# A change to a kernel

A Trainium2 kernel in raw Bass. Each change is traced through the code before it is run; then its result is given, and at the end why.

## The inputs

From the reference program:

~~~python
kernel_name = 'mk_gnn_ffn_d1_gnn_r8_986ba8'
~~~

The reference program's inputs, by name, type and shape:

~~~text
x: float32 [1250, 768]
src: int32 [40000]
dst: int32 [40000]
L0_gnn_W1: float32 [768, 2048]
L0_gnn_att_src1: float32 [4, 512]
L0_gnn_att_dst1: float32 [4, 512]
L0_gnn_b1: float32 [2048]
L0_gnn_W2: float32 [2048, 768]
L0_gnn_att_src2: float32 [1, 768]
L0_gnn_att_dst2: float32 [1, 768]
L0_gnn_b2: float32 [768]
L0_ffn_Wqkv: float32 [768, 2304]
L0_ffn_Wproj: float32 [768, 768]
L0_ffn_Wrouter: float32 [768, 8]
L0_ffn_W1: float32 [8, 768, 384]
L0_ffn_W2: float32 [8, 384, 768]
L0_ffn_ln1_g: float32 [768]
L0_ffn_ln1_b: float32 [768]
L0_ffn_ln2_g: float32 [768]
L0_ffn_ln2_b: float32 [768]
~~~

## The kernel

This version passes the check below. Parts that the changes do not touch are left out, as marked.

~~~python
from contextlib import ExitStack
import numpy as np
import concourse.bass as bass
from concourse import mybir
DT = mybir.dt
F32, F16, BF16, I32, U16 = DT.float32, DT.float16, DT.bfloat16, DT.int32, DT.uint16
ALU = mybir.AluOpType
ACT = mybir.ActivationFunctionType
AX = mybir.AxisListType
P = 128
N = 1250
NT = -(-N // P)
NPAD = NT * P
LAST = N - (NT - 1) * P
D = 768
DC = D // P
HID, HEADS = 512, 4
HC = HID * HEADS // P
EDGES = 40000
FF, EXPERTS = 384, 8
FC = FF // P
# ... lines 22 to 28 left out
DHALF = D // 2
# ... lines 30 to 33 left out
def sbuf(nc, scope, name, shape, dtype):
    return scope.enter_context(nc.sbuf_tensor(name, shape, dtype))
def semaphore(nc, scope, name):
    sem = scope.enter_context(nc.semaphore(name))
    State.used.append(sem)
    return sem
# ... lines 40 to 43 left out
def load_nodes(eng, tile, dram, sem):
    full = (NT - 1) * P
    eng.dma_start(tile[:, 0:NT - 1, :], dram[0:full, :].rearrange("(t p) d -> p t d", p=P)).then_inc(sem, 16)
    eng.dma_start(tile[0:LAST, NT - 1, :], dram[full:N, :]).then_inc(sem, 16)
# ... lines 48 to 54 left out
def constants(nc, s):
    with ExitStack() as scope:
        zeroed = semaphore(nc, scope, "c_zeroed")
        ident_done = semaphore(nc, scope, "c_ident_done")
# ... lines 59 to 62 left out
            pool.wait_ge(zeroed, 1)
            pool.affine_select(out=s.ident[:, :], in_=s.ident[:, :], compare_op=ALU.not_equal, fill=1.0,
                               base=0, pattern=[[-1, P]], channel_multiplier=1).then_inc(ident_done, 1)
        @block.vector
        def _(dve):
            dve.memset(s.ones[:, :], 1.0)
            dve.memset(s.ones16[:, :], 1.0)
            dve.wait_ge(ident_done, 1)
# ... lines 71 to 77 stand in the diff
        sb = lambda name, shape, dtype: sbuf(nc, scope, f"{tag}_{name}", shape, dtype)
        sem = lambda name: semaphore(nc, scope, f"{tag}_{name}")
        stats = sb("stats", [P, NT, 2, 6], F32)
        moments = sb("moments", [P, NT, 2], F32)
        variance = sb("variance", [P, NT], F32)
        deviation = sb("deviation", [P, NT], F32)
        inverse = sb("inverse", [P, NT], F32)
        scratch = sb("scratch", [P, NT, D], F32) if twice else None
        affine = gain is not None
        if affine:
            gb = sb("gain_bias", [P, 2, DC], F32)
            shifted = sb("shifted", [P, 4, 512], F32)
        loaded = sem("loaded")
        kept = sem("kept")
        gb_loaded = sem("gb_loaded")
        pads_zeroed = sem("pads_zeroed")
        dve_step = sem("dve_step")
        variance_ready = sem("variance_ready")
        deviation_ready = sem("deviation_ready")
        normed = sem("normed")
        turned = sem("turned")
        shifted_ready = sem("shifted_ready")
        hi_ready = sem("hi_ready")
        lo_ready = sem("lo_ready")
        groups = [(c, g) for c in range(DC) for g in range(3)]
        width = [512, 512, NPAD - 1024]
        final = scratch if twice else out_norm
        passes = 2 if twice else 1
        block = scope.enter_context(nc.Block())
        @block.sync
# ... lines 108 to 116 stand in the diff
                sp.dma_start(keep[full:N, :], x[0:LAST, NT - 1, :]).then_inc(kept, 16)
                sp.wait_ge(kept, 32)
            if affine:
                with nc.allow_non_contiguous_dma(reason="one short vector per partition"):
                    sp.dma_start(gb[:, 0, :], gain.rearrange("(c p) -> p c", p=P)).then_inc(gb_loaded, 16)
                    sp.dma_start(gb[:, 1, :], bias.rearrange("(c p) -> p c", p=P)).then_inc(gb_loaded, 16)
        @block.vector
        def _(dve):
            steps = [0]
            def link(ins):
# ... lines 127 to 134 stand in the diff
                dst = out_norm if n == 0 else scratch
                for t in range(NT):
                    for half in range(2):
                        ins = dve.bn_stats(stats[:, t, half, :], src[:, t, half * DHALF:(half + 1) * DHALF])
                link(ins)
                for t in range(NT):
                    ins = dve.bn_aggr(moments[:, t, :], stats[:, t, :, :].rearrange("p a b -> p (a b)"))
                link(ins)
# ... lines 143 to 145 left out
                if keep is not None and n == 0:
                    dve.wait_ge(kept, 32)
                for t in range(NT):
                    ins = dve.tensor_scalar(dst[:, t, :], src[:, t, :], moments[:, t, 0:1], inverse[:, t:t + 1],
                                            ALU.subtract, ALU.mult)
                    if n == passes - 1:
                        ins.then_inc(normed, 1)
# ... lines 153 to 187 left out
        def _(pe):
            for n, (c, g) in enumerate(groups):
                pe.wait_ge(normed, min(4 * g + 4, NT))
                if n >= 4:
                    pe.wait_ge(lo_ready, n - 3)
                for t in range(4 * g, min(4 * g + 4, NT)):
                    ins = pe.transpose(s.ps[n % 4][:, (t % 4) * P:(t % 4 + 1) * P],
                                       final[:, t, c * P:(c + 1) * P], s.ident[:, :])
                ins.then_inc(turned, 1)
TILE_E = 125
GROUP = 10
TILES_E = EDGES // TILE_E
GROUPS_E = TILES_E // GROUP
# ... lines 201 to 207 stand in the diff
        sb = lambda name, shape, dtype: sbuf(nc, scope, f"e_{name}", shape, dtype)
        sem = lambda name: semaphore(nc, scope, f"e_{name}")
        src_i = sb("src_i", [P, 3, TILE_E], I32)
        dst_i = sb("dst_i", [P, 3, TILE_E], I32)
        part_i = sb("part_i", [P, 2, 3, TILE_E], I32)
        part_f = sb("part_f", [P, 3, 3, TILE_E], F32)
        extent = sb("extent", [P, 6], F32)
        least = sb("least", [1, GROUPS_E], F32)
# ... lines 216 to 219 left out
        base = sb("base", [P, GROUPS_E], F32)
        table = sb("table", [P, GROUPS_E, 4, GROUP], F32)
        inside = sb("inside", [P, GROUPS_E, GROUP], F32)
        mine = sb("mine", [P, 4, GROUP], F32)
        test = sb("test", [P, GROUP], F32)
        iota_i = sb("iota_i", [P, KEYS], I32)
        iota = sb("iota", [P, KEYS], F16)
        one_key = sb("one_key", [P, GROUP, KEYS], F16)
# ... lines 228 to 233 stand in the diff
        extent_ready = sem("extent_ready")
        extent_turned = sem("extent_turned")
        least_ready = sem("least_ready")
        base_turned = sem("base_turned")
        windows_ready = sem("windows_ready")
        group_step = sem("group_step")
        keys_made = sem("keys_made")
        key_onehots = sem("key_onehots")
# ... lines 242 to 248 left out
        piece_added = sem("piece_added")
        block = scope.enter_context(nc.Block())
        def first_banks(g):
            return (s.ps[6], s.ps[7]) if g % 2 == 0 else (s.ps[1], s.ps[5])
        @block.sync
        def _(sp):
            for dst_tile, dram in ((src_i, s.src), (dst_i, s.dst)):
                sp.dma_start(dst_tile[:, 0:2, :], dram[0:2 * P * TILE_E].rearrange("(a p e) -> p a e", a=2, e=TILE_E)
# ... lines 257 to 262 stand in the diff
            pool.wait_ge(keys_made, 1)
            for n in range(TILES_E):
                g, j = divmod(n, GROUP)
                if j not in POOL_TILES:
                    continue
                if n >= GROUP:
                    pool.wait_ge(first_used, n - GROUP + 1)
                pool.tensor_scalar(one_src[0:TILE_E, j, :], iota[0:TILE_E, 0:P], table[0:TILE_E, g, 1, j:j + 1], None,
                                   ALU.is_equal).then_inc(src_onehots, 1)
        @block.vector
        def _(dve):
            steps = [0]
            def link(ins):
# ... lines 276 to 281 stand in the diff
            dve.tensor_copy(iota[:, :], iota_i[:, :])
            dve.wait_ge(loaded, 64)
            for a, (_, k) in enumerate(chunks):
                dve.tensor_scalar(part_i[0:k, 0, a, :], src_i[0:k, a, :], 7, 6, ALU.logical_shift_right,
                                  ALU.logical_shift_left)
                dve.tensor_scalar(part_i[0:k, 1, a, :], src_i[0:k, a, :], P - 1, None, ALU.bitwise_and)
                ins = dve.tensor_copy(part_f[0:k, 2, a, :], dst_i[0:k, a, :])
# ... lines 289 to 411 left out
        def _(pe):
# ... lines 413 to 441 left out
            with pe.If(more > 0):
                visit = pe.alloc_register("e_pe_visit")
                pe.reg_mov(visit, 0)
                with pe.Fori(0, GROUPS_E) as g:
                    windows = pe.value_load(window_i[0:1, bass.ds(g, 1), 1], min_val=0, max_val=N // WIN)
                    with pe.If(windows > 0), pe.Fori(0, windows):
                        v = pe.snap(visit)
                        pe.wait_ge(piece_added, v + 1)
                        for j in range(GROUP):
                            pe.wait_ge(onehots_ready, v * GROUP + (j + 1))
                            for half in range(2):
                                ins = pe.matmul(s.ps[6 + half][:, 0:KEYS // 2], one_src[0:TILE_E, j, :],
                                                one_key[0:TILE_E, j, half * KEYS // 2:(half + 1) * KEYS // 2],
# ... lines 455 to 475 stand in the diff
        summed = sem("summed")
        hi_ready = sem("hi_ready")
        lo_ready = sem("lo_ready")
        block = scope.enter_context(nc.Block())
        @block.sync
        def _(sp):
# ... lines 482 to 489 stand in the diff
                    sp.dma_start(att[:, j % 2, i, :], vector[j:j + 1, :].to_broadcast([P, cols])
                                 ).then_inc(att_loaded[j % 2], 16)
        @block.scalar
        def _(act):
            def split(j):
                act.wait_ge(w_loaded, 16 * (j + 1))
                if j >= 2:
                    act.wait_ge(summed, NT * (j - 1))
                act.activation(w_hi[:, j % 2, :, :], w32[:, :, :], ACT.Copy, scale=WSCALE).then_inc(w_hi_ready, 1)
            split(0)
            for j in range(heads):
                if j + 1 < heads:
                    act.wait_ge(w_lo_ready, j + 1)
                    split(j + 1)
                for t in range(NT):
                    n = j * NT + t
                    act.wait_ge(summed, n + 1)
                    act.activation(h_hi[:, t, j * cols:(j + 1) * cols], s.ps[n % 4][:, 0:cols], ACT.Copy,
                                   scale=1 / WSCALE).then_inc(hi_ready, 1)
        @block.vector
        def _(dve):
            def split(j):
                dve.wait_ge(w_hi_ready, j + 1)
                dve.scalar_tensor_tensor(out=w_lo[:, j % 2, :, :], in0=w32[:, :, :], scalar=WSCALE,
# ... lines 514 to 516 left out
            for j in range(heads):
                if j + 1 < heads:
                    split(j + 1)
                dve.wait_ge(att_loaded[j % 2], 32 * (j // 2 + 1))
                for t in range(NT):
                    n = j * NT + t
                    dve.wait_ge(hi_ready, n + 1)
                    for i in range(2):
                        if n >= 1:
                            dve.wait_ge(lo_ready, n)
                        dve.tensor_tensor_reduce(out=product[:, i, :], in0=s.ps[n % 4][:, 0:cols],
                                                 in1=att[:, j % 2, i, :], scale=1 / WSCALE, scalar=0.0, op0=ALU.mult,
                                                 op1=ALU.add, accum_out=attention[:, t, i * heads + j:i * heads + j + 1])
                    dve.scalar_tensor_tensor(out=h_lo[:, t, j * cols:(j + 1) * cols], in0=s.ps[n % 4][:, 0:cols],
                                             scalar=1 / WSCALE, in1=h_hi[:, t, j * cols:(j + 1) * cols],
                                             op0=ALU.mult, op1=ALU.subtract).then_inc(lo_ready, 1)
        @block.tensor
        def _(pe):
            for j in range(heads):
                pe.wait_ge(w_lo_ready, j + 1)
                for t in range(NT):
# ... lines 538 to 540 left out
                    for k in range(kc):
                        ins = pair_product(pe, s.ps[n % 4][:, 0:cols], xt_hi[:, k, t * P:(t + 1) * P],
                                           xt_lo[:, k, t * P:(t + 1) * P], w_hi[:, j % 2, k, :],
                                           w_lo[:, j % 2, k, :], k == 0, k == kc - 1)
                    ins.then_inc(summed, 1)
def edge_maxima(nc, s, tag, heads, attention, source02, offsets, offsets_b=None):
    with ExitStack() as scope:
        sb = lambda name, shape, dtype: sbuf(nc, scope, f"{tag}_{name}", shape, dtype)
        sem = lambda name: semaphore(nc, scope, f"{tag}_{name}")
# ... lines 550 to 552 left out
        att_b = s.x1[:, :, :].rearrange("p t d -> p (t d)")[:, 0:heads * NPAD].rearrange("p (j n) -> p j n", j=heads)
        shifted = sb("shifted", [P, NPAD], F32)
        greatest = sb("greatest", [P, NT, heads], F32)
        maximum = sb("maximum", [P, NT, heads], F32)
# ... lines 557 to 572 left out
        spreads = [(j, g) for j in range(heads) for g in range(3)]
        block = scope.enter_context(nc.Block())
        @block.vector
        def _(dve):
# ... lines 577 to 585 left out
            link(dve.tensor_scalar(source02[:, :, 0:heads], attention[:, :, 0:heads], SLOPE, None, ALU.mult))
            dve.wait_ge(spread_copied, len(spreads))
            for t in range(NT):
                dve.wait_ge(mask_copied, t + 1)
                for j in range(heads):
# ... lines 591 to 596 left out
            dest = attention[:, :, heads:2 * heads]
# ... lines 598 to 601 left out
            dve.tensor_tensor(pairs[:, :, 0:heads, 0], dest, maximum[:, :, :], ALU.subtract)
            dve.scalar_tensor_tensor(out=pairs[:, :, 0:heads, 1], in0=dest, scalar=SLOPE, in1=maximum[:, :, :],
                                     op0=ALU.mult, op1=ALU.subtract).then_inc(rest_ready, 1)
        @block.tensor
        def _(pe):
            k = 2 * heads
            for t in range(NT):
                ins = pe.transpose(s.ps[t // 4][0:k, (t % 4) * P:(t % 4 + 1) * P], attention[:, t, 0:k], s.ident[:, :])
# ... lines 610 to 630 left out
            if offsets_b is not None:
# ... lines 632 to 638 left out
        def _(act):
            k = 2 * heads
# ... lines 641 to 660 left out
            if offsets_b is not None:
# ... lines 662 to 669 left out
class EdgeWeights:
    KP = NT // 2
    SLOTS = 4
    def __init__(self, nc, s, scope, tag, units, width, attention, source02, offsets, off_places, in_psum,
                 lo=None):
        self.in_psum = in_psum
        self.s, self.units, self.attention, self.source02 = s, units, attention, source02
        self.offsets, self.off_places = offsets, off_places
        self.steps = len(units) * self.KP
        self.hi = sbuf(nc, scope, f"{tag}_p_hi", [P, 2, NT, width], F16)
        self.lo = sbuf(nc, scope, f"{tag}_p_lo", [P, 2, NT, width], F16) if lo is None else lo
        self.work = sbuf(nc, scope, f"{tag}_work", [P, self.SLOTS, 2, width], F32)
        self.offsets_spread = semaphore(nc, scope, f"{tag}_offsets_spread")
        self.upper_ready = semaphore(nc, scope, f"{tag}_upper_ready")
        self.score_ready = semaphore(nc, scope, f"{tag}_score_ready")
        self.exp_ready = semaphore(nc, scope, f"{tag}_exp_ready")
        self.weight_ready = semaphore(nc, scope, f"{tag}_weight_ready")
        self.hi_ready = semaphore(nc, scope, f"{tag}_hi_ready")
        self.lo_ready = semaphore(nc, scope, f"{tag}_lo_ready")
    def place(self, n):
        u, q = divmod(n, self.KP)
# ... lines 691 to 700 left out
    def act_upper(self, act, n):
# ... lines 702 to 706 left out
        for i in range(2):
            act.activation(work[:, i, :], self.off_places(u)[0], ACT.Identity,
                           bias=self.attention[:, k + i, j:j + 1]).then_inc(self.upper_ready, 1)
# ... lines 710 to 736 left out
def aggregate_heads(nc, s, attention, source02, offsets, h_hi, h_lo, bias, scratch_hi, scratch_lo, ahead):
    units = [(j, block) for j in range(HEADS) for block in BLOCKS]
    HCC = HID // P
    chunks = len(units) * HCC
    with ExitStack() as scope:
        sb = lambda name, shape, dtype: sbuf(nc, scope, f"g1_{name}", shape, dtype)
        sem = lambda name: semaphore(nc, scope, f"g1_{name}")
# ... lines 744 to 746 left out
        spare = s.x1[:, :, :].rearrange("p t d -> p (t d)").bitcast(F16)[:, 0:2 * NT * 512]
        weights = EdgeWeights(nc, s, scope, "g1", units, 512, attention, source02, offsets, off_places,
# ... lines 749 to 751 left out
        expd = s.x1[:, :, :].rearrange("p t d -> p (t d)")[:, NT * 512:(NT + 2) * 512].rearrange("p (a w) -> p a w", a=2)
# ... lines 753 to 770 left out
        slot_after = {u * EdgeWeights.KP + due[i]: (u - 1) * HCC + i for u in range(1, len(units)) for i in range(HCC)}
# ... lines 772 to 774 left out
        def _(sp):
            ahead(sp)
            with nc.allow_non_contiguous_dma(reason="one short vector per partition"):
                sp.dma_start(b1[:, :], bias.rearrange("(c p) -> p c", p=P)).then_inc(b1_loaded, 16)
# ... lines 779 to 786 left out
        def _(act):
            def finish(slot):
                if 0 <= slot - 1 < chunks:
# ... lines 790 to 794 left out
                    act.activation(out_hi[:, n % 2, 0:w], value[:, n % 2, 0:w], ACT.Copy, bias=-1.0
                                   ).then_inc(out_hi_ready, 1)
                if slot < chunks:
# ... lines 798 to 801 left out
                    act.activation(expd[:, n % 2, 0:w], value[:, n % 2, 0:w], ACT.Exp, bias=b1[:, col:col + 1]
                                   ).then_inc(exp2_ready, 1)
                    act.wait_ge(exp2_ready, n + 1)
                    act.activation(value[:, n % 2, 0:w], value[:, n % 2, 0:w], ACT.Relu, bias=b1[:, col:col + 1]
# ... lines 806 to 861 left out
        def _(pe):
            weights.spread(pe, 0)
            weights.spread(pe, 1)
            for u, (j, (at, w)) in enumerate(units):
                pe.wait_ge(weights.lo_ready, EdgeWeights.KP * (u + 1))
# ... lines 867 to 875 left out
                for c in range(HCC):
# ... lines 877 to 880 left out
                    for k in range(NT):
                        ins = pair_product(pe, AGG[n % 3][:, 0:w], h_hi[:, k, cols], h_lo[:, k, cols],
# ... lines 883 to 885 left out
def load_w2(eng, w32, weights, q, sem):
    eng.dma_start(w32[:, q % W2_SLOTS, :], weights[q * P:(q + 1) * P, :]).then_inc(sem, 16)
def project_hidden(nc, s, weights, w32, w_loaded, att_src, att_dst, scratch_hi, scratch_lo, h_hi, h_lo, attention):
    with ExitStack() as scope:
        sb = lambda name, shape, dtype: sbuf(nc, scope, f"p2_{name}", shape, dtype)
        sem = lambda name: semaphore(nc, scope, f"p2_{name}")
        w_hi = sb("w_hi", [P, HC, D], F16)
        w_lo = sb("w_lo", [P, HC, D], F16)
        x_hi = sb("x_hi", [P, 2, HC, 256], F16)
        x_lo = sb("x_lo", [P, 2, HC, 256], F16)
        att = sb("att", [P, 2, D], F32)
        product = sb("product", [P, 2, DHALF], F32)
        halves = sb("halves", [P, NT, 2, 2], F32)
        x_loaded = [sem(f"x_loaded{i}") for i in range(2)]
# ... lines 900 to 909 left out
        def _(sp):
            for q in range(W2_SLOTS, HC):
                sp.wait_ge(w_lo_ready, q - W2_SLOTS + 1)
                load_w2(sp, w32, weights, q, w_loaded[q % W2_SLOTS])
        @block.gpsimd
        def _(pool):
            for i, vector in enumerate((att_src, att_dst)):
                pool.dma_start(att[:, i, :], vector[0:1, :].to_broadcast([P, D])).then_inc(att_loaded, 16)
            for b, (at, w) in enumerate(blocks):
                if b >= 2:
                    pool.wait_ge(summed, 4 * (b - 1))
                for tile, dram in ((x_hi, scratch_hi), (x_lo, scratch_lo)):
                    pool.dma_start(tile[:, b % 2, :, 0:w], dram[:, :, at:at + w].rearrange("c p n -> p c n")
                                   ).then_inc(x_loaded[b % 2], 16)
        @block.scalar
        def _(act):
            for q in range(HC):
                act.wait_ge(w_loaded[q % W2_SLOTS], 16 * (q // W2_SLOTS + 1))
                act.activation(w_hi[:, q, :], w32[:, q % W2_SLOTS, :], ACT.Copy, scale=WSCALE).then_inc(w_hi_ready, 1)
            for n in range(2 * NT):
# ... lines 930 to 932 left out
                act.activation(h_hi[0:r, t, cols], s.ps[n % 6][0:r, 0:DHALF], ACT.Copy, scale=1 / WSCALE
                               ).then_inc(hi_ready, 1)
        @block.vector
        def _(dve):
            for q in range(HC):
                dve.wait_ge(w_hi_ready, q + 1)
                dve.scalar_tensor_tensor(out=w_lo[:, q, :], in0=w32[:, q % W2_SLOTS, :], scalar=WSCALE,
                                         in1=w_hi[:, q, :], op0=ALU.mult, op1=ALU.subtract).then_inc(w_lo_ready, 1)
            dve.memset(h_hi[:, :, D:D + 2], 0.0)
            dve.memset(h_lo[:, :, D:D + 2], 0.0)
            dve.memset(h_hi[96:P, NT - 1, 0:D], 0.0)
            dve.memset(h_lo[96:P, NT - 1, 0:D], 0.0)
# ... lines 945 to 947 left out
            dve.memset(h_hi[:, :, D:D + 1], 1.0)
            for n in range(2 * NT):
# ... lines 950 to 958 left out
                dve.scalar_tensor_tensor(out=h_lo[0:r, t, cols], in0=s.ps[n % 6][0:r, 0:DHALF], scalar=1 / WSCALE,
                                         in1=h_hi[0:r, t, cols], op0=ALU.mult, op1=ALU.subtract).then_inc(lo_ready, 1)
            dve.wait_ge(lo_ready, 2 * NT)
            dve.tensor_tensor(attention[:, :, 0:2], halves[:, :, :, 0], halves[:, :, :, 1], ALU.add)
        @block.tensor
        def _(pe):
            for b in range(2):
                pe.wait_ge(x_loaded[b], 32)
# ... lines 967 to 976 left out
            for n in range(6, 2 * NT):
# ... lines 978 to 980 left out
                pe.wait_ge(x_loaded[b % 2], 32 * (b // 2 + 1))
# ... lines 982 to 987 left out
def aggregate_nodes(nc, s, attention, source02, offsets_b, h_hi, h_lo, x_dram, bias, x1):
    units = [(0, (at, min(256, N - at))) for at in range(0, N, 256)]
    with ExitStack() as scope:
        sb = lambda name, shape, dtype: sbuf(nc, scope, f"g2_{name}", shape, dtype)
        sem = lambda name: semaphore(nc, scope, f"g2_{name}")
# ... lines 993 to 995 left out
        weights = EdgeWeights(nc, s, scope, "g2", units, 256, attention, source02, None, off_places, False)
        b2 = sb("b2", [P, D], F32)
        inverse = sb("inverse", [P, NT], F32)
        loaded = sem("loaded")
        pads_zeroed = sem("pads_zeroed")
# ... lines 1001 to 1006 left out
        def _(sp):
            sp.dma_start(b2[:, :], bias.rearrange("(a d) -> a d", a=1).to_broadcast([P, D])).then_inc(loaded, 16)
            sp.wait_ge(pads_zeroed, 1)
            load_nodes(sp, x1, x_dram, loaded)
# ... lines 1011 to 1020 left out
        def _(dve):
            def finish(t):
# ... lines 1023 to 1027 left out
                for half, bank in ((0, lead), (1, tail)):
                    cols = slice(half * DHALF, (half + 1) * DHALF)
                    dve.scalar_tensor_tensor(out=x1[0:r, t, cols], in0=bank[0:r, 0:DHALF],
                                             scalar=inverse[0:r, t:t + 1], in1=x1[0:r, t, cols], op0=ALU.mult,
                                             op1=ALU.add).then_inc(added, 1)
            dve.memset(x1[96:P, NT - 1, :], 0.0).then_inc(pads_zeroed, 1)
            for n in range(weights.steps + 1):
                if n < weights.steps:
# ... lines 1036 to 1042 stand in the diff
                                          ).then_inc(based, 1)
                    dve.wait_ge(based, NT)
                u, q = divmod(n, EdgeWeights.KP)
                if 1 <= u < len(units) and q in (2, 4):
                    finish(2 * (u - 1) + q // 2 - 1)
            finish(NT - 2)
            finish(NT - 1)
        @block.gpsimd
# ... lines 1051 to 1054 left out
        def _(pe):
            for t in range(NT):
                u, at = t // 2, (t % 2) * P
                r = rows(t)
                if t % 2 == 0:
                    pe.wait_ge(weights.lo_ready, EdgeWeights.KP * (u + 1))
# ... lines 1061 to 1063 left out
                for half, bank in ((0, lead), (1, tail)):
                    cols = slice(half * DHALF, (half + 1) * DHALF + half)
                    out = bank[0:r, 0:DHALF + half]
                    for k in range(NT):
                        ins = pair_product(pe, out, weights.hi[:, u % 2, k, at:at + r],
                                           weights.lo[:, u % 2, k, at:at + r], h_hi[:, k, cols], h_lo[:, k, cols],
                                           k == 0, k == NT - 1)
                ins.then_inc(summed, 1)
def load_qkv(eng, w32, w_qkv, i, m, sem):
    eng.dma_start(w32[:, (3 * i + m) % 2, :, :], w_qkv[:, m * D + i * P:m * D + (i + 1) * P]
                  .rearrange("(k p) n -> p k n", p=P)).then_inc(sem, 16)
def attend(nc, s, xt, w_qkv, w32, w_loaded, out_hi, out_lo):
# ... lines 1076 to 1099 left out
    with ExitStack() as scope:
        sb = lambda name, shape, dtype: sbuf(nc, scope, f"a_{name}", shape, dtype)
        sem = lambda name: semaphore(nc, scope, f"a_{name}")
        w_hi = sb("w_hi", [P, 3, DC, P], F16)
        w_lo = sb("w_lo", [P, 3, DC, P], F16)
# ... lines 1105 to 1146 left out
        def wait_lo(eng, n):
            eng.wait_ge(lo_ready[n % 2], n // 2 + 1)
        def split_weights(eng, n):
            i, b, k, at, w, r = slot(n)
            eng.wait_ge(hi_ready, n + 1)
            eng.tensor_tensor(p_lo[0:r, n % RING, :, 0:w], work[0:r, n % RING, :, 0:w], p_hi[0:r, n % RING, :, 0:w],
# ... lines 1153 to 1185 left out
        def _(sp):
            for n in range(3 * PAIRS):
# ... lines 1188 to 1191 left out
                load_qkv(sp, w32, w_qkv, i, m, w_loaded[n % 2])
# ... lines 1193 to 1205 left out
        def _(act):
            def split(i, m):
                n = 3 * i + m
                act.wait_ge(w_loaded[n % 2], 16 * (n // 2 + 1))
                if i >= 1:
                    act.wait_ge(job_product, (i - 1) * JOBS + (QK_JOBS if m < 2 else LAST_V + 1))
                act.activation(w_hi[:, m, :, :], w32[:, n % 2, :, :], ACT.Copy, scale=WSCALE).then_inc(w_hi_ready, 1)
# ... lines 1213 to 1268 left out
        def _(dve):
            def split(i, m):
                n = 3 * i + m
                dve.wait_ge(w_hi_ready, n + 1)
                dve.scalar_tensor_tensor(out=w_lo[:, m, :, :], in0=w32[:, n % 2, :, :], scalar=WSCALE,
# ... lines 1274 to 1349 left out
        def _(pe):
            xt_hi, xt_lo = xt
            def job(i, n):
# ... lines 1353 to 1356 left out
                if kind == "qk":
# ... lines 1358 to 1361 left out
                    for k in range(DC):
                        cols = slice(g * 512, g * 512 + w)
                        ins = pair_product(pe, bank[:, 0:w], w_hi[:, m, k, :], w_lo[:, m, k, :], xt_hi[:, k, cols],
                                           xt_lo[:, k, cols], k == 0, k == DC - 1)
                elif kind == "v":
# ... lines 1367 to 1369 left out
                    for t in range(4 * g, min(4 * g + 4, NT)):
                        for k in range(DC):
                            nodes = slice(t * P, (t + 1) * P)
                            ins = pair_product(pe, bank[:, (t % 4) * P:(t % 4 + 1) * P], xt_hi[:, k, nodes],
                                               xt_lo[:, k, nodes], w_hi[:, 2, k, :], w_lo[:, 2, k, :], k == 0,
                                               k == DC - 1)
# ... lines 1376 to 1434 left out
def project_out(nc, s, xt, w_proj, x2):
    with ExitStack() as scope:
        w32 = sbuf(nc, scope, "o_w32", [P, DC, D], F32)
        w_hi = sbuf(nc, scope, "o_w_hi", [P, DC, D], F16)
        w_lo = sbuf(nc, scope, "o_w_lo", [P, DC, D], F16)
        w_loaded = [semaphore(nc, scope, f"o_w_loaded{i}") for i in range(DC)]
        w_hi_ready = semaphore(nc, scope, "o_w_hi_ready")
        w_lo_ready = semaphore(nc, scope, "o_w_lo_ready")
        summed = semaphore(nc, scope, "o_summed")
        added = semaphore(nc, scope, "o_added")
        block = scope.enter_context(nc.Block())
        @block.sync
        def _(sp):
            for k in range(DC):
                sp.dma_start(w32[:, k, :], w_proj[k * P:(k + 1) * P, :]).then_inc(w_loaded[k], 16)
        @block.scalar
        def _(act):
            for k in range(DC):
                act.wait_ge(w_loaded[k], 16)
                act.activation(w_hi[:, k, :], w32[:, k, :], ACT.Copy, scale=WSCALE).then_inc(w_hi_ready, 1)
        @block.vector
        def _(dve):
            for k in range(DC):
                dve.wait_ge(w_hi_ready, k + 1)
                dve.scalar_tensor_tensor(out=w_lo[:, k, :], in0=w32[:, k, :], scalar=WSCALE, in1=w_hi[:, k, :],
# ... lines 1460 to 1467 left out
        def _(pe):
            for n in range(2 * NT):
# ... lines 1470 to 1474 left out
                for k in range(DC):
                    if n == 0:
                        pe.wait_ge(w_lo_ready, k + 1)
                    ins = pair_product(pe, s.ps[n % 4][0:rows(t), 0:DHALF], xt[0][:, k, nodes], xt[1][:, k, nodes],
                                       w_hi[:, k, cols], w_lo[:, k, cols], k == 0, k == DC - 1)
                ins.then_inc(summed, 1)
def route(nc, s, xt, w_router, gates, residual, x1_dram):
    with ExitStack() as scope:
        sb = lambda name, shape, dtype: sbuf(nc, scope, f"r_{name}", shape, dtype)
        sem = lambda name: semaphore(nc, scope, f"r_{name}")
        w32 = sb("w32", [P, DC, EXPERTS], F32)
        w_hi = sb("w_hi", [P, DC, EXPERTS], F16)
        w_lo = sb("w_lo", [P, DC, EXPERTS], F16)
        logits = sb("logits", [P, NT, EXPERTS], F32)
        above = sb("above", [P, NT, EXPERTS, EXPERTS], F32)
        equal = sb("equal", [P, NT, EXPERTS, EXPERTS], F32)
        lower = sb("lower", [P, EXPERTS, EXPERTS], F32)
        rank = sb("rank", [P, NT, EXPERTS], F32)
        largest = sb("largest", [P, NT], F32)
        total = sb("total", [P, NT], F32)
        x1 = sb("x1", [P, NT, D], F32)
        loaded = sem("loaded")
# ... lines 1497 to 1505 left out
        def _(sp):
            with nc.allow_non_contiguous_dma(reason="eight columns"):
                sp.dma_start(w32[:, :, :], w_router.rearrange("(k p) n -> p k n", p=P)).then_inc(loaded, 16)
            load_nodes(sp, x1, x1_dram, x1_loaded)
        @block.gpsimd
        def _(pool):
            pool.memset(lower[:, :, :], 1.0).then_inc(lower_ready, 1)
            pool.wait_ge(lower_ready, 1)
            pool.affine_select(out=lower[:, :, :], in_=lower[:, :, :], compare_op=ALU.is_gt, fill=0.0, base=0,
                               pattern=[[1, EXPERTS], [-1, EXPERTS]], channel_multiplier=0).then_inc(lower_ready, 1)
        @block.vector
        def _(dve):
# ... lines 1518 to 1522 left out
            four = [P, NT, EXPERTS, EXPERTS]
            dve.wait_ge(loaded, 16)
            link(dve.tensor_scalar(w_hi[:, :, :], w32[:, :, :], WSCALE, None, ALU.mult))
            dve.scalar_tensor_tensor(out=w_lo[:, :, :], in0=w32[:, :, :], scalar=WSCALE, in1=w_hi[:, :, :],
                                     op0=ALU.mult, op1=ALU.subtract).then_inc(split, 1)
            dve.wait_ge(summed, 1)
            link(dve.tensor_scalar(logits[:, :, :].rearrange("p t e -> p (t e)"), s.ps[0][:, 0:NT * EXPERTS],
# ... lines 1530 to 1540 left out
            dve.tensor_tensor(logits[:, :, :], logits[:, :, :],
                              largest[:, :].unsqueeze(2).to_broadcast([P, NT, EXPERTS]), ALU.subtract
                              ).then_inc(shifted, 1)
            dve.wait_ge(exp_ready, 1)
            link(dve.scalar_tensor_tensor(out=gates[:, :, :], in0=rank[:, :, :], scalar=2.0, in1=gates[:, :, :],
                                          op0=ALU.is_lt, op1=ALU.mult))
            link(dve.tensor_reduce(total[:, :], gates[:, :, :], AX.X, ALU.add))
            link(dve.reciprocal(total[:, :], total[:, :]))
            dve.scalar_tensor_tensor(out=gates[:, :, :], in0=gates[:, :, :], scalar=1 / WSCALE,
                                     in1=total[:, :].unsqueeze(2).to_broadcast([P, NT, EXPERTS]), op0=ALU.mult,
                                     op1=ALU.mult)
            dve.wait_ge(x1_loaded, 32)
            for t in range(NT):
                dve.tensor_tensor(residual[0:rows(t), t, :], residual[0:rows(t), t, :], x1[0:rows(t), t, :], ALU.add)
        @block.scalar
        def _(act):
            act.wait_ge(shifted, 1)
            act.activation(gates[:, :, :], logits[:, :, :], ACT.Exp).then_inc(exp_ready, 1)
        @block.tensor
        def _(pe):
            pe.wait_ge(split, 1)
            for t in range(NT):
                nodes = slice(t * P, (t + 1) * P)
                for k in range(DC):
# ... lines 1565 to 1581 stand in the diff
        gelu_ready = sem("gelu_ready")
        h_hi_ready = sem("h_hi_ready")
        h_lo_ready = sem("h_lo_ready")
        down_summed = sem("down_summed")
        added = sem("added")
        stored = sem("stored")
        UP = FC * len(BLOCKS)
        DOWN = 2 * NT
        ups = [(f, g) for g in range(len(BLOCKS)) for f in range(FC)]
# ... lines 1591 to 1603 stand in the diff
            sp.wait_ge(stored, 16 * NT)
        @block.scalar
        def _(act):
            def split(e):
                act.wait_ge(a_loaded, 16 * (e + 1))
                if e >= 2:
                    act.wait_ge(up_summed, UP * (e - 1))
                act.activation(a_hi[:, e % 2, :, :], a32[:, :, :], ACT.Copy, scale=WSCALE).then_inc(a_hi_ready, 1)
                act.wait_ge(b_loaded, 16 * (e + 1))
                if e >= 2:
                    act.wait_ge(down_summed, DOWN * (e - 1))
                act.activation(b_hi[:, e % 2, :, :], b32[:, :, :], ACT.Copy, scale=WSCALE).then_inc(b_hi_ready, 1)
            split(0)
            for e in range(EXPERTS):
                for c, (f, g) in enumerate(ups):
# ... lines 1619 to 1628 left out
                    act.activation(h_hi[:, e % 2, f, at:at + w], hidden[:, n % 3, 0:w], ACT.Copy).then_inc(h_hi_ready, 1)
                if e + 1 < EXPERTS:
                    split(e + 1)
        @block.vector
        def _(dve):
            def split(e):
                dve.wait_ge(a_hi_ready, e + 1)
                dve.scalar_tensor_tensor(out=a_lo[:, e % 2, :, :], in0=a32[:, :, :], scalar=WSCALE,
                                         in1=a_hi[:, e % 2, :, :], op0=ALU.mult, op1=ALU.subtract).then_inc(a_lo_ready, 1)
                dve.wait_ge(b_hi_ready, e + 1)
                dve.scalar_tensor_tensor(out=b_lo[:, e % 2, :, :], in0=b32[:, :, :], scalar=WSCALE,
                                         in1=b_hi[:, e % 2, :, :], op0=ALU.mult, op1=ALU.subtract).then_inc(b_lo_ready, 1)
            def up(e):
                for c, (f, g) in enumerate(ups):
# ... lines 1643 to 1645 left out
                    dve.tensor_tensor(h_lo[:, e % 2, f, at:at + w], hidden[:, n % 3, 0:w],
                                      h_hi[:, e % 2, f, at:at + w], ALU.subtract).then_inc(h_lo_ready, 1)
            split(0)
            up(0)
            for e in range(EXPERTS):
                if e + 1 < EXPERTS:
                    split(e + 1)
                for c in range(DOWN):
# ... lines 1654 to 1656 left out
                    place = result[0:r, t, half * DHALF:(half + 1) * DHALF]
# ... lines 1658 to 1660 left out
                    dve.scalar_tensor_tensor(out=place, in0=s.ps[4 + n % 4][0:r, 0:DHALF],
                                             scalar=gates[0:r, t, e:e + 1], in1=place, op0=ALU.mult, op1=ALU.add
                                             ).then_inc(added, 1)
                if e + 1 < EXPERTS:
                    up(e + 1)
        @block.tensor
        def _(pe):
            for e in range(EXPERTS):
                pe.wait_ge(a_lo_ready, e + 1)
                for c, (f, g) in enumerate(ups):
# ... lines 1671 to 1674 left out
                    for k in range(DC):
                        cols = slice(f * P, (f + 1) * P)
                        ins = pair_product(pe, s.ps[n % 4][:, 0:w], a_hi[:, e % 2, k, cols], a_lo[:, e % 2, k, cols],
                                           xt[0][:, k, at:at + w], xt[1][:, k, at:at + w], k == 0, k == DC - 1)
                    ins.then_inc(up_summed, 1)
                pe.wait_ge(b_lo_ready, e + 1)
                for c in range(DOWN):
# ... lines 1682 to 1684 left out
                    pe.wait_ge(h_lo_ready, e * UP + FC * (t // 4 + 1))
                    if n >= 4:
                        pe.wait_ge(added, n - 3)
                    for f in range(FC):
                        cols = slice(half * DHALF, (half + 1) * DHALF)
                        ins = pair_product(pe, s.ps[4 + n % 4][0:r, 0:DHALF], h_hi[:, e % 2, f, t * P:t * P + r],
                                           h_lo[:, e % 2, f, t * P:t * P + r], b_hi[:, e % 2, f, cols],
                                           b_lo[:, e % 2, f, cols], f == 0, f == FC - 1)
                    ins.then_inc(down_summed, 1)
def ffn(nc, s, a, out):
    x1_dram = nc.dram_tensor("x1_kept", (N, D), F32, kind="Internal").ap()
    with ExitStack() as scope:
        xt = [sbuf(nc, scope, f"fxt_{i}", [P, DC, NPAD], F16) for i in ("hi", "lo")]
        with ExitStack() as inner:
            heads_t = [sbuf(nc, inner, f"heads_{i}", [P, DC, NPAD], F16) for i in ("hi", "lo")]
            with ExitStack() as attention:
                qkv_w32 = sbuf(nc, attention, "qkv_w32", [P, 2, DC, P], F32)
                qkv_loaded = [semaphore(nc, attention, f"qkv_loaded{i}") for i in range(2)]
                def load_first_qkv(sp):
                    for m in range(2):
                        load_qkv(sp, qkv_w32, a["L0_ffn_Wqkv"], 0, m, qkv_loaded[m])
                norm_transpose(nc, s, "n1", s.x1, s.x1, xt, twice=True, gain=a["L0_ffn_ln1_g"],
# ... lines 1707 to 1718 stand in the diff
    s.ident_bf = sbuf(nc, scope, "ident_bf", [P, P], BF16)
    s.ident16 = sbuf(nc, scope, "ident16", [P, P], F16)
    s.ones = sbuf(nc, scope, "ones", [P, P], F32)
    s.ones16 = sbuf(nc, scope, "ones16", [P, P], F16)
    s.sel = sbuf(nc, scope, "sel", [8, 8, P], F32)
    s.x1 = sbuf(nc, scope, "x1", [P, NT, D], F32)
    constants(nc, s)
def gnn(nc, s, a):
    hidden_hi = nc.dram_tensor("hidden_hi", (HC, P, N), F16, kind="Internal").ap()
    hidden_lo = nc.dram_tensor("hidden_lo", (HC, P, N), F16, kind="Internal").ap()
    with ExitStack() as scope:
        s.CT = sbuf(nc, scope, "CT", [P, NT, CT_COLS], U16)
# ... lines 1731 to 1737 stand in the diff
            for q in range(W2_SLOTS):
                load_w2(sp, w2_32, a["L0_gnn_W2"], q, w2_loaded[q])
        with ExitStack() as layer:
            h_hi = sbuf(nc, layer, "h_hi", [P, NT, HEADS * HID], F16)
# ... lines 1742 to 1749 stand in the diff
                            load_first_w2)
        h_hi = sbuf(nc, scope, "h2_hi", [P, NT, D + 2], F16)
        h_lo = sbuf(nc, scope, "h2_lo", [P, NT, D + 2], F16)
        project_hidden(nc, s, a["L0_gnn_W2"], w2_32, w2_loaded, a["L0_gnn_att_src2"], a["L0_gnn_att_dst2"], hidden_hi, hidden_lo,
                       h_hi, h_lo, attention)
        offsets_b = sbuf(nc, scope, "offsets_b", [P, 2, NPAD], F32)
        edge_maxima(nc, s, "m2", 1, attention, source02, offsets, offsets_b)
        aggregate_nodes(nc, s, attention, source02, offsets_b, h_hi, h_lo, a["x"], a["L0_gnn_b2"], s.x1)
# ... lines 1758 to 1769 left out
def kernel(**inputs):
# ... lines 1771 to 1778 left out
    out = nc.dram_tensor("out_0", (N, D), F32, kind="ExternalOutput").ap()
# ... lines 1780 to 1782 left out
~~~

## The check

Each version is built for the chip and then run in the instruction-level simulator with its race detector on. The run must end, and the outputs must be finite and agree with the reference within bounds. A version can fail by a data race, a semaphore race, a deadlock, NaN or inf, wrong values, a read of memory that it has not written, or a refusal by the build. The simulator fills memory that was never written with NaN and refuses most reads of bytes that still belong to an earlier tile.

## Change 1, to the kernel above

~~~diff
--- before.py
+++ after.py
@@ -71,7 +71,7 @@
             dve.tensor_copy(s.ident_bf[:, :], s.ident[:, :])
             dve.tensor_copy(s.ident16[:, :], s.ident[:, :])
             dve.tensor_copy(s.sel[:, :, :], s.ident[0:8, 0:8].unsqueeze(2).to_broadcast([8, 8, P]))
-def norm_transpose(nc, s, tag, x, out_norm, xt, twice=False, gain=None, bias=None, load=None,
+def norm_transpose(nc, s, tag, x, out_norm, xt, twice=False, gain=None, bias=None, loaded=None,
                    keep=None, ahead=None):
     xt_hi, xt_lo = xt
     with ExitStack() as scope:
@@ -108,9 +108,6 @@
         def _(sp):
             if ahead is not None:
                 ahead(sp)
-            if load is not None:
-                sp.wait_ge(pads_zeroed, 1)
-                load_nodes(sp, x, load, loaded)
             if keep is not None:
                 full = (NT - 1) * P
                 sp.dma_start(keep[0:full, :].rearrange("(t p) d -> p t d", p=P), x[:, 0:NT - 1, :]).then_inc(kept, 16)
@@ -127,8 +124,7 @@
                 steps[0] += 1
                 ins.then_inc(dve_step, 1)
                 dve.wait_ge(dve_step, steps[0])
-            if load is not None:
-                dve.memset(x[96:P, NT - 1, :], 0.0).then_inc(pads_zeroed, 1)
+            if loaded is not None:
                 dve.wait_ge(loaded, 32)
             for n in range(passes):
                 src = x if n == 0 else out_norm
@@ -201,7 +197,7 @@
 WIN = 64
 KEYS = NT * WIN
 CT_COLS = NPAD + WIN
-def count_edges(nc, s):
+def count_edges(nc, s, x, x_loaded):
     POOL_TILES = (1, 3, 4, 6, 8, 9)
     chunks = [(0, P), (P, P), (2 * P, TILES_E - 2 * P)]
     with ExitStack() as scope:
@@ -228,6 +224,7 @@
         one_src = sb("one_src", [P, GROUP, P], F16)
         loaded = sem("loaded")
         iota_ready = sem("iota_ready")
+        pads_zeroed = sem("pads_zeroed")
         dve_step = sem("dve_step")
         parts_ready = sem("parts_ready")
         parts_turned = sem("parts_turned")
@@ -257,6 +254,8 @@
                              ).then_inc(loaded, 16)
                 sp.dma_start(dst_tile[0:chunks[2][1], 2, :], dram[2 * P * TILE_E:EDGES].rearrange("(p e) -> p e", e=TILE_E)
                              ).then_inc(loaded, 16)
+            sp.wait_ge(pads_zeroed, 1)
+            load_nodes(sp, s.x1, x, x_loaded)
         @block.gpsimd
         def _(pool):
             pool.iota(iota_i[:, :], pattern=[[1, KEYS]], base=0, channel_multiplier=0).then_inc(iota_ready, 1)
@@ -276,6 +275,7 @@
                 steps[0] += 1
                 ins.then_inc(dve_step, 1)
                 dve.wait_ge(dve_step, steps[0])
+            dve.memset(s.x1[96:P, NT - 1, :], 0.0).then_inc(pads_zeroed, 1)
             dve.memset(s.CT[:, :, :], 0)
             link(dve.memset(extent[:, :], 0.0))
             dve.wait_ge(iota_ready, 1)
@@ -455,21 +455,22 @@
                                                 start=(j == 0), stop=(j == GROUP - 1))
                             ins.then_inc(slots_used, 1)
                         pe.reg_add(visit, visit, 1)
-def project_nodes(nc, s, tag, xt, weights, att_src, att_dst, heads, h_hi, h_lo, attention, load_xt=None):
+def load_head(eng, w32, weights, j, cols, sem):
+    eng.dma_start(w32[:, :, :], weights[:, j * cols:(j + 1) * cols].rearrange("(k p) n -> p k n", p=P)
+                  ).then_inc(sem, 16)
+def project_nodes(nc, s, tag, xt, weights, w32, w_loaded, att_src, att_dst, heads, h_hi, h_lo, attention, load_xt=None):
     cols = weights.shape[1] // heads
     kc = weights.shape[0] // P
     xt_hi, xt_lo = xt
     with ExitStack() as scope:
         sb = lambda name, shape, dtype: sbuf(nc, scope, f"{tag}_{name}", shape, dtype)
         sem = lambda name: semaphore(nc, scope, f"{tag}_{name}")
-        w32 = sb("w32", [P, kc, cols], F32)
         split_w = s.x1[:, :, :].rearrange("p t d -> p (t d)").bitcast(F16)[:, 0:4 * kc * cols].rearrange(
             "p (i a k n) -> p i a k n", i=2, a=2, k=kc)
         w_hi, w_lo = split_w[:, 0], split_w[:, 1]
         att = sb("att", [P, 2, 2, cols], F32)
         product = s.x1[:, :, :].rearrange("p t d -> p (t d)")[:, 2 * kc * cols:2 * (kc + 1) * cols].rearrange(
             "p (i n) -> p i n", i=2)
-        w_loaded = sem("w_loaded")
         att_loaded = [sem(f"att_loaded{i}") for i in range(2)]
         w_hi_ready = sem("w_hi_ready")
         w_lo_ready = sem("w_lo_ready")
@@ -482,8 +483,7 @@
             for j in range(heads):
                 if j >= 1:
                     sp.wait_ge(w_lo_ready, j)
-                sp.dma_start(w32[:, :, :], weights[:, j * cols:(j + 1) * cols].rearrange("(k p) n -> p k n", p=P)
-                             ).then_inc(w_loaded, 16)
+                    load_head(sp, w32, weights, j, cols, w_loaded)
                 if j >= 2:
                     sp.wait_ge(lo_ready, NT * (j - 1))
                 for i, vector in enumerate((att_src, att_dst)):
@@ -1036,7 +1036,7 @@
                     weights.dve_score(dve, n)
                 if n >= 1:
                     weights.dve_weight(dve, n - 1)
-                if n == 0:
+                if n == EdgeWeights.KP:
                     dve.wait_ge(loaded, 48)
                     for t in range(NT):
                         dve.tensor_tensor(x1[0:rows(t), t, :], x1[0:rows(t), t, :], b2[0:rows(t), :], ALU.add
@@ -1565,17 +1565,19 @@
                     ins = pair_product(pe, s.ps[0][:, t * EXPERTS:(t + 1) * EXPERTS], xt[0][:, k, nodes],
                                        xt[1][:, k, nodes], w_hi[:, k, :], w_lo[:, k, :], k == 0, k == DC - 1)
             ins.then_inc(summed, 1)
-def experts(nc, s, xt, w1, w2, gates, result, out):
+def load_expert(eng, a32, b32, w1, w2, e, a_loaded, b_loaded):
+    if a_loaded is not None:
+        eng.dma_start(a32[:, :, :], w1[e].rearrange("(k p) n -> p k n", p=P)).then_inc(a_loaded, 16)
+    if b_loaded is not None:
+        eng.dma_start(b32[:, :, :], w2[e].rearrange("(k p) n -> p k n", p=P)).then_inc(b_loaded, 16)
+def experts(nc, s, xt, w1, w2, a32, b32, a_loaded, b_loaded, gates, result, out):
     with ExitStack() as scope:
         sb = lambda name, shape, dtype: sbuf(nc, scope, f"x_{name}", shape, dtype)
         sem = lambda name: semaphore(nc, scope, f"x_{name}")
-        a32 = sb("a32", [P, DC, FF], F32)
-        b32 = sb("b32", [P, FC, D], F32)
         a_hi, a_lo = sb("a_hi", [P, 2, DC, FF], F16), sb("a_lo", [P, 2, DC, FF], F16)
         b_hi, b_lo = sb("b_hi", [P, 2, FC, D], F16), sb("b_lo", [P, 2, FC, D], F16)
         hidden = sb("hidden", [P, 3, 512], F32)
         h_hi, h_lo = sb("h_hi", [P, 2, FC, NPAD], F16), sb("h_lo", [P, 2, FC, NPAD], F16)
-        a_loaded, b_loaded = sem("a_loaded"), sem("b_loaded")
         a_hi_ready, a_lo_ready = sem("a_hi_ready"), sem("a_lo_ready")
         b_hi_ready, b_lo_ready = sem("b_hi_ready"), sem("b_lo_ready")
         up_summed = sem("up_summed")
@@ -1591,13 +1593,11 @@
         block = scope.enter_context(nc.Block())
         @block.sync
         def _(sp):
-            for e in range(EXPERTS):
-                if e >= 1:
-                    sp.wait_ge(a_lo_ready, e)
-                sp.dma_start(a32[:, :, :], w1[e].rearrange("(k p) n -> p k n", p=P)).then_inc(a_loaded, 16)
-                if e >= 1:
-                    sp.wait_ge(b_lo_ready, e)
-                sp.dma_start(b32[:, :, :], w2[e].rearrange("(k p) n -> p k n", p=P)).then_inc(b_loaded, 16)
+            for e in range(1, EXPERTS):
+                sp.wait_ge(a_lo_ready, e)
+                load_expert(sp, a32, b32, w1, w2, e, a_loaded, None)
+                sp.wait_ge(b_lo_ready, e)
+                load_expert(sp, a32, b32, w1, w2, e, None, b_loaded)
             for t in range(NT):
                 sp.wait_ge(added, (EXPERTS - 1) * DOWN + 2 * (t + 1))
                 sp.dma_start(out[t * P:t * P + rows(t), :], result[0:rows(t), t, :]).then_inc(stored, 16)
@@ -1707,12 +1707,17 @@
                                bias=a["L0_ffn_ln1_b"], keep=x1_dram, ahead=load_first_qkv)
                 attend(nc, s, xt, a["L0_ffn_Wqkv"], qkv_w32, qkv_loaded, *heads_t)
             project_out(nc, s, heads_t, a["L0_ffn_Wproj"], s.x1)
+        a32 = sbuf(nc, scope, "a32", [P, DC, FF], F32)
+        b32 = sbuf(nc, scope, "b32", [P, FC, D], F32)
+        a_loaded, b_loaded = semaphore(nc, scope, "a_loaded"), semaphore(nc, scope, "b_loaded")
         with ExitStack() as inner:
             normed = sbuf(nc, inner, "normed", [P, NT, D], F32)
-            norm_transpose(nc, s, "n2", s.x1, normed, xt, gain=a["L0_ffn_ln2_g"], bias=a["L0_ffn_ln2_b"])
+            norm_transpose(nc, s, "n2", s.x1, normed, xt, gain=a["L0_ffn_ln2_g"], bias=a["L0_ffn_ln2_b"],
+                           ahead=lambda sp: load_expert(sp, a32, b32, a["L0_ffn_W1"], a["L0_ffn_W2"], 0, a_loaded,
+                                                        b_loaded))
         gates = sbuf(nc, scope, "gates", [P, NT, EXPERTS], F32)
         route(nc, s, xt, a["L0_ffn_Wrouter"], gates, s.x1, x1_dram)
-        experts(nc, s, xt, a["L0_ffn_W1"], a["L0_ffn_W2"], gates, s.x1, out)
+        experts(nc, s, xt, a["L0_ffn_W1"], a["L0_ffn_W2"], a32, b32, a_loaded, b_loaded, gates, s.x1, out)
 def setup(nc, s, scope):
     s.ps = [scope.enter_context(nc.psum_tensor(f"bank{i}", [P, 512], F32)) for i in range(8)]
     s.ident = sbuf(nc, scope, "ident", [P, P], F32)
@@ -1731,7 +1736,8 @@
         attention = sbuf(nc, scope, "attention", [P, NT, 8], F32)
         source02 = sbuf(nc, scope, "source02", [P, NT, HEADS], F32)
         offsets = sbuf(nc, scope, "offsets", [8, NPAD], F32)
-        count_edges(nc, s)
+        x_loaded = semaphore(nc, scope, "x_loaded")
+        count_edges(nc, s, a["x"], x_loaded)
         w2_32 = sbuf(nc, scope, "w2_32", [P, W2_SLOTS, D], F32)
         w2_loaded = [semaphore(nc, scope, f"w2_loaded{i}") for i in range(W2_SLOTS)]
         def load_first_w2(sp):
@@ -1742,8 +1748,11 @@
             h_lo = sbuf(nc, layer, "h_lo", [P, NT, HEADS * HID], F16)
             with ExitStack() as inner:
                 xt = [sbuf(nc, inner, f"xt_{i}", [P, DC, NPAD], F16) for i in ("hi", "lo")]
-                norm_transpose(nc, s, "n0", s.x1, s.x1, xt, load=a["x"])
-                project_nodes(nc, s, "p1", xt, a["L0_gnn_W1"], a["L0_gnn_att_src1"], a["L0_gnn_att_dst1"], HEADS,
+                w1_32 = sbuf(nc, inner, "w1_32", [P, DC, HID], F32)
+                w1_loaded = semaphore(nc, inner, "w1_loaded")
+                norm_transpose(nc, s, "n0", s.x1, s.x1, xt, loaded=x_loaded,
+                               ahead=lambda sp: load_head(sp, w1_32, a["L0_gnn_W1"], 0, HID, w1_loaded))
+                project_nodes(nc, s, "p1", xt, a["L0_gnn_W1"], w1_32, w1_loaded, a["L0_gnn_att_src1"], a["L0_gnn_att_dst1"], HEADS,
                               h_hi, h_lo, attention)
             edge_maxima(nc, s, "m1", HEADS, attention, source02, offsets)
             aggregate_heads(nc, s, attention, source02, offsets, h_hi, h_lo, a["L0_gnn_b1"], hidden_hi, hidden_lo,
~~~

### Trace

1. The diff, hunk by hunk.
- a) `norm_transpose`: parameter `load` becomes `loaded`.
- b) Its sync block loses the wait on `pads_zeroed` and the `load_nodes` call.
- c) Its vector block loses the memset of `x[96:P, NT - 1, :]`; the guard becomes `if loaded is not None:` before `dve.wait_ge(loaded, 32)`.
- d) `count_edges` takes `x, x_loaded`, gains semaphore `pads_zeroed`, a sync wait with `load_nodes(sp, s.x1, x, x_loaded)`, and a DVE memset of the pad rows of `s.x1`.
- e) `load_head` is new; `project_nodes` takes `w32, w_loaded` from outside and loads only heads j >= 1.
- f) `aggregate_nodes`: the bias add moves from n == 0 to n == KP.
- g) `load_expert` is new; `experts` takes `a32, b32, a_loaded, b_loaded` from outside and loads only e >= 1.
- h) `ffn` allocates `a32`, `b32` and their semaphores, and loads expert 0 in n2's `ahead`.
- i) `gnn` allocates `x_loaded`, `w1_32`, `w1_loaded`, and rewires the calls.

2. Hunk a, the names. The new signature has `loaded=None`. The hunk covers lines 71 to 77 and the next one starts at 108, so the body between them stays as printed. That body holds, after the tiles, `loaded = sem("loaded")`, next to `kept = sem("kept")`. Does this line touch the parameter? In Python an assignment in a function body rebinds the parameter of the same name. From that line on, `loaded` is a fresh semaphore named `n0_loaded`, `n1_loaded` or `n2_loaded`, and the semaphore handed in by the caller is unreachable inside the function.

3. Hunk c, the guard. `def _(dve)` closes over the local `loaded`. Its value is the fresh semaphore in every call, so `if loaded is not None:` is true for n0, n1 and n2 alike. Each emits `dve.wait_ge(loaded, 32)`.

4. Who increments that semaphore? Before the change, the sync block did so by `load_nodes(sp, x, load, loaded)`, two DMAs of 16 each, total 32. Hunk b deletes that call. The remaining printed sync lines increment `kept` and `gb_loaded`; `ahead(sp)` for n0 is `load_head(sp, w1_32, a["L0_gnn_W1"], 0, HID, w1_loaded)`, which increments `w1_loaded` by 16. For n2 it increments `a_loaded` and `b_loaded`. The scalar block and part of the vector block fall in lines left out at 153 to 187, but those belong to passing code in which the only producer needed for 32 was `load_nodes`, with any surplus unneeded by the wait. The printed PE block waits on `normed`, `lo_ready` and increments `turned`. No printed line increments the fresh semaphore. Its value stays 0 against a target of 32.

5. What follows in n0. DVE executes `dve.wait_ge(loaded, 32)` before the first `bn_stats`. It stays there: `dve_step` is never incremented, `normed` stays 0, and PE at n = 0 waits `normed >= min(4, 10)` = 4. Block n0 never ends. The DMA pair into `s.x1` does complete, but on `x_loaded`, which reaches 32 with nobody waiting on it.

6. Does an earlier part fail first? `count_edges` runs before n0. DVE: `dve.memset(s.x1[96:P, NT - 1, :], 0.0).then_inc(pads_zeroed, 1)`; sync: four edge DMAs, `sp.wait_ge(pads_zeroed, 1)`, then the load. LAST is 1250 - 1152 = 98, so rows 96 and 97 of tile 9 are both memset and loaded, and the wait orders the two. The memset starts at partition 96, a quadrant start, and is the first access of `s.x1` after `setup`. `loaded` there (four increments of 16, wait 64) is separate from `x_loaded`, so the counts do not mix. Whether lines 289 to 411 use `s.x1` cannot be seen; the verdict does not rest on it. `pads_zeroed` is a local of `count_edges`, one increment, one wait.

7. Hunk e. `w32` is now `w1_32`, [128, 6, 512] fp32, 12 KiB per partition, and D/P = 6 = kc, HID = 512 = cols, so the shapes agree. For j = 0 the data comes from n0's `ahead`: `w1_loaded` reaches 16, and scalar `split(0)` waits 16. For j = 1 sync waits `w_lo_ready` >= 1, then loads, giving 32, and `split(1)` waits 32. For j = 3 sync waits 3, giving 64. The buffer is one slot and is refilled only after both the hi and the lo split have read it, since lo follows hi. This closes.

8. Hunk f. The units start at n = KP * u, with KP = 5. The add runs at n = 5, where u = 1 and q = 0; the first `finish` runs at n = 7, where u = 1 and q = 2. The add therefore still precedes `finish(0)` on DVE, with `dve.wait_ge(based, NT)` between them. `steps` is 25, so n = 5 is reached. `loaded` needs 48: 16 from `b2`, 32 from the nodes. Nothing wrong there.

9. Hunks g and h. `a32` is 6 * 384 * 4 = 9216 bytes, `b32` 3 * 768 * 4 = 9216 bytes. They now coexist with `normed` (30720 bytes) and the n2 tiles, after `heads_t` (two of 15360 bytes) and `project_out`'s tiles are freed. Expert 0 puts 16 on `a_loaded` and 16 on `b_loaded`; `split(0)` waits 16 on each. Expert 1 is loaded after `a_lo_ready` >= 1 and `b_lo_ready` >= 1 respectively, for 32. Expert 7 ends at 128. These counts agree, and `load_expert` skips the argument given as None.

10. Could the build refuse first? All names in the calls resolve: `norm_transpose(..., loaded=x_loaded, ...)` is a legal keyword, the rebinding is legal Python, and a wait on a semaphore without an increment is not an illegal operand. The growth in space is small where the tiles move. No read of unwritten memory comes before the stop, since DVE halts before reading `s.x1` in n0.

11. Weighing. The one certain fault is in n0: the line `loaded = sem("loaded")` hides the `x_loaded` handed in, and `dve.wait_ge(loaded, 32)` waits on a semaphore that nothing increments. It occurs on every schedule and stops the DVE before any normalisation. The other places traced close. The expected failure is a hang in the first `norm_transpose`, reported as a deadlock.

Verdict before the run: it deadlocks (chance of passing: 3 in 100).

### Result

The version deadlocked.

~~~text
DeadlockException: Deadlock detected!
simulate(): machine quiescent with 57 timeline(s) still parked — deadlock:
  core 0 I-3626: parked on SemWait { wait: SyncWait { sync_type: semaphore, id: 129, ant_name: Some("n0_loaded"), wait_mode: sem_ge_imm, wait_value: Some(32), wait_reg: None }, receive_overhead_ns: 7 }
  core 0 I-3711: parked on SemWait { wait: SyncWait { sync_type: semaphore, id: 134, ant_name: Some("n0_variance_ready"), wait_mode: sem_ge_imm, wait_value: Some(1), wait_reg: None }, receive_overhead_ns: 8 }
[cut]
~~~

## Trying a fix

Steps 2 to 5 found it: I-3626 is the DVE wait for 32 on `n0_loaded`, the semaphore that `loaded = sem("loaded")` binds over the parameter. Dropping that line restores `x_loaded` in n0 and None in n1 and n2. No other printed place repeats the slip.

~~~diff
--- before.py
+++ after.py
@@ -88,5 +88,4 @@
             gb = sb("gain_bias", [P, 2, DC], F32)
             shifted = sb("shifted", [P, 4, 512], F32)
-        loaded = sem("loaded")
         kept = sem("kept")
         gb_loaded = sem("gb_loaded")
~~~

In n0 the DVE then waits for 32 on `x_loaded`, which the two node loads of `count_edges` raise; n1 and n2 skip the wait. The memset of the pad rows is ordered through `pads_zeroed` and those loads. No tile or count is added. What remains is a fault hidden behind the stop: a use of `s.x1` in the left-out lines of `count_edges`, or in the prefetches that had not yet run. The printed lines give no sign of one. Chance of passing: 88 in 100.

The patched version passed the check.

The run confirms that the missing increments were the whole obstacle: with the line gone the version passes, though it was not run on a chip. The patch cures the fault, adds no wait and gives up nothing of the change. It leaves `pads_zeroed = sem("pads_zeroed")` in `norm_transpose` without a printed use, which is harmless. The moved bias add and the early loads passed together; no run tested one alone.

## Why change 1 failed

The rule is Python's: an assignment in a function body rebinds a parameter of the same name, and the nested blocks close over the rebound value. Before the change the parameter was called `load`, and the function filled its own semaphore through `load_nodes(sp, x, load, loaded)`, so the same line did no harm.

A chip would likely hang as well: the Trainium skill's page "Debugging Trainium Hangs" lists unsatisfiable semaphore waits as a usual cause.

The trace in hindsight. Steps 2 to 4 decided it: the rebinding, the guard true in all three calls, the deleted increments of 16 + 16.

Step 4 argued about the left-out lines 153 to 187 from what the passing code needed; the message settles that doubt, since the wait stayed parked. Step 6 left open whether lines 289 to 411 use `s.x1`. The first run stopped in n0 without a race being printed, and the patched version passed with the early load kept. Steps 7 to 9, on `w1_32`, the bias add at n = 5 and the expert loads, agree with that pass in the simulator.

To carry over. When a change adds or renames a parameter of a function, check whether the body assigns that name, and find for every wait on it the increments on the object the name then holds.
